# Graph layer with edge aggregation, linear attention and top-2 expert feed-forward

A Trainium2 kernel in raw Bass, and a series of changes to it. Each change is traced through the code, then its result is given.

The kernel processes 6272 padded node rows as 49 tiles of 128 in a sequence of blocks, and in each block the engines run their own instruction streams ordered by semaphores. The first block normalizes `x`, transposes it through `psA` and multiplies by `wn`, storing `xnT_d` and `support_d`. The second block runs 49 trips; each loads one tile into the single buffer `xk`, forms keys and values in `psA`, adds their products into `dots`, and handles four groups of gathered edges by one-hot matmuls into `psB[0]` that the vector engine adds to `acc`. Later blocks add the attention and self terms, choose two experts per row, scatter rows to expert slots, run the expert layers and combine the results. Helpers such as `over_tiles`, `over_tiles_lagged` and `over_slots` walk tiles over two buffer halves, and many semaphores receive starting increments so that first uses pass.

## The inputs

The reference program's inputs, by name, type and shape:

~~~text
x: float32 [6250, 256]
src: int32 [200000]
dst: int32 [200000]
edge_weight: float32 [200000]
L0_gnn_W_self: float32 [256, 256]
L0_gnn_W_neighbor: float32 [256, 256]
L0_gnn_bias: float32 [256]
L0_mix_w_qkv: float32 [1536, 256]
L0_mix_w_out: float32 [256, 512]
L0_mix_b_out: float32 [256]
L0_ffn_Wg: float32 [8, 256]
L0_ffn_bg: float32 [8]
L0_ffn_W1: float32 [8, 1024, 256]
L0_ffn_b1: float32 [8, 1024]
L0_ffn_W2: float32 [8, 256, 1024]
L0_ffn_b2: float32 [8, 256]
~~~

## The kernel

This version passes the check below. Parts that the changes do not touch are left out, as marked.

~~~python
import numpy as np
import concourse.bass as bass
from concourse import mybir
from contextlib import ExitStack
F32 = mybir.dt.float32
I32 = mybir.dt.int32
ALU = mybir.AluOpType
ACT = mybir.ActivationFunctionType
AX = mybir.AxisListType
P = 128
NODES = 6250
TILES = -(-NODES // P)
ROWS = TILES * P
D = 256
KD = D // P
EDGES = 200000
GT = 8
RING = 4
GROUPS = RING * -(-EDGES // (P * GT * RING))
ECOLS = GROUPS * GT
HEADS, DH = 8, 64
INNER = HEADS * DH
PAIRS = INNER // P
E, H = 8, 1024
HJ = H // P
TOPK = 2
SLOT_TILES = 2 * -(-((ROWS * TOPK + E * (P - 1)) // P) // 2)
LEAST_TILES = ROWS * TOPK // P
EPS = 1e-5
assert TILES % 2 == 1
HALF = TILES // 2
# ... lines 32 to 36 left out
class Arena:
    def __init__(self, tensor):
        self.tensor, self.at = tensor, 0
    def take(self, *shape, dtype=F32):
        n = int(np.prod(shape))
        view = self.tensor[:, self.at:self.at + n]
        self.at += n
        if dtype != F32:
            view = view.bitcast(dtype)
        if len(shape) == 2:
            view = view.rearrange("p (a b) -> p a b", a=shape[0])
        elif len(shape) == 3:
            view = view.rearrange("p (a b c) -> p a b c", a=shape[0], b=shape[1])
        return view
class Tile:
    def __init__(self, t, s, uses):
        self.t, self.s, self.uses = t, s, uses
def over_tiles(eng, body):
    body(Tile(0, 0, 0))
    body(Tile(1, 1, 0))
    with eng.Fori(1, HALF) as i:
        body(Tile(i * 2, 0, i))
        body(Tile(i * 2 + 1, 1, i))
    body(Tile(TILES - 1, 0, HALF))
def over_tiles_lagged(eng, head, both, tail):
    head(Tile(0, 0, 0))
    both(Tile(1, 1, 0), Tile(0, 0, 0))
    both(Tile(2, 0, 1), Tile(1, 1, 0))
    with eng.Fori(1, HALF) as i:
        both(Tile(i * 2 + 1, 1, i), Tile(i * 2, 0, i))
        both(Tile(i * 2 + 2, 0, i + 1), Tile(i * 2 + 1, 1, i))
    tail(Tile(TILES - 1, 0, HALF))
def wait(eng, semaphore, value):
    if not isinstance(value, int) or value > 0:
        eng.wait_ge(semaphore, value)
class Steps:
    def __init__(self, eng, s):
        self.eng, self.s, self.n = eng, s, 0
    def __call__(self, ins):
        ins.then_inc(self.s, 1)
        self.n += 1
        self.eng.wait_ge(self.s, self.n)
def graph_layer(nc, x, src, dst, ew, w_self, w_nb, gnn_bias, w_q, w_kv, w_o, b_out, w_g, b_g, w_1, b_1, w_2, b_2, out):
    ctx = ExitStack()
    with ctx:
        def sb(name, shape, dt=F32):
            return ctx.enter_context(nc.sbuf_tensor(name, shape, dt))
        def ps(name, cols):
            return ctx.enter_context(nc.psum_tensor(name, [P, cols], F32))
        def sem(name):
            return ctx.enter_context(nc.semaphore(name))
        support_d = nc.dram_tensor("support_d", (ROWS, D), F32).ap()
        xnT_d = nc.dram_tensor("xnT_d", (TILES, P, D), F32).ap()
        x1_d = nc.dram_tensor("x1_d", (ROWS, D), F32).ap()
        xslot_d = nc.dram_tensor("xslot_d", (SLOT_TILES * P, D), F32).ap()
        yslot_d = nc.dram_tensor("yslot_d", (SLOT_TILES * P, D), F32).ap()
# ... lines 93 to 113 left out
        posx = sb("posx", [P, 2, TOPK], I32)
        ttab = sb("ttab", [1, 1 + SLOT_TILES], I32)
        wg = sb("wg", [P, KD, E])
        bg = sb("bg", [P, E])
# ... lines 118 to 127 left out
        G = early.take(RING, GT, D)
        S = early.take(GT, P)
# ... lines 130 to 147 left out
        grow = early.take(6, GROUPS)
        zrow = early.take(7, D)
        assert early.at <= big.shape[1], early.at
        GH = GROUPS // 2
        psA = [ps(f"psA{i}", 512) for i in range(2)]
        psB = [ps(f"psB{i}", 512) for i in range(2)]
        psC = [ps(f"psC{i}", 512) for i in range(2)]
        psD = ps("psD", 512)
        psE = ps("psE", 512)
        passed = sem("passed")
        def wait_apart(eng, *waits):
            for w, v in waits:
                wait(eng, w, v)
            if any(not isinstance(v, int) for _, v in waits):
                eng.sem_inc(passed, 1)
        def within(v, low, high):
            return nc.s_assert_within(v, low, high, skip_runtime_bounds_check_because="it follows from the tables")
        def flat(v):
            return v.rearrange("p k n -> p (k n)")
        def per_head(v):
            return v.rearrange("p (h e) -> p h e", e=DH)
        def moments(step):
            me, ve, mo, vo = (st[:, :, i] for i in (1, 2, 4, 5))
            step(nc.vector.tensor_tensor(tmpa, me, mo, ALU.add))
            step(nc.vector.tensor_scalar(mean, tmpa, 0.5, None, ALU.mult))
            step(nc.vector.tensor_tensor(tmpb, me, mo, ALU.subtract))
            step(nc.vector.tensor_tensor(tmpa, tmpb, tmpb, ALU.mult))
# ... lines 175 to 187 left out
        sup_out = [sem(f"sup_out{s}") for s in range(2)]
        with nc.Block() as block:
            @block.sync
            def _(sp):
                sp.dma_start(dsti, dst).then_inc(e_in, 16)
                for c in range(7):
                    sp.dma_start(acc[:, 7 * c:7 * c + 7, :], rows(x)[:, 7 * c:7 * c + 7, :]).then_inc(x_in[c], 16)
                sp.dma_start(wn, w_nb.rearrange("(k p) d -> p k d", p=P)).then_inc(w_in, 16)
                sp.wait_ge(zeroed, 1)
                xz = rows(xslot_d)
                zs = list(range(0, SLOT_TILES, 7))
                for z in zs:
                    n = min(7, SLOT_TILES - z)
                    sp.dma_start(xz[:, z:z + n, :], zrow[:, 0:n, :]).then_inc(xs_zero, 16)
                for z in range(LEAST_TILES, SLOT_TILES, 7):
                    n = min(7, SLOT_TILES - z)
                    sp.dma_start(rows(yslot_d)[:, z:z + n, :], zrow[:, 0:n, :]).then_inc(xs_zero, 16)
                    zs.append(z)
                def store(c):
                    sp.wait_ge(xT_ready, c.t + 3)
                    sp.dma_start(xnT_d[bass.ds(c.t, 1), :, :].rearrange("a p d -> (a p) d"),
                                 flat(xT[:, c.s, :, :])).then_inc(xT_out[c.s], 16)
                    sp.wait_ge(sup_ready, c.t + 3)
                    sp.dma_start(support_d[bass.ds(c.t * P, P), :], sup[:, c.s, :]).then_inc(sup_out[c.s], 16)
                over_tiles(sp, store)
                sp.wait_ge(xs_zero, 16 * len(zs))
                for o in (xT_out, sup_out):
                    sp.wait_ge(o[0], 16 * (HALF + 1))
                    sp.wait_ge(o[1], 16 * HALF)
            @block.gpsimd
            def _(pool):
                nc.gpsimd.memset(ident[:, :], 0.0).then_inc(k_done, 1)
                nc.gpsimd.memset(before[:, :], 1.0).then_inc(k_done, 1)
                nc.gpsimd.memset(ones[:, :], 1.0).then_inc(k_done, 1)
                nc.gpsimd.memset(epsc[:, :], EPS).then_inc(k_done, 1)
                nc.gpsimd.memset(zrow, 0.0).then_inc(zeroed, 1)
                nc.gpsimd.iota(iota_i[:, :], pattern=[[1, P]], base=0, channel_multiplier=0).then_inc(k_done, 1)
                pool.wait_ge(k_done, 5)
                nc.gpsimd.affine_select(out=ident[:, :], in_=ident[:, :], compare_op=ALU.not_equal, fill=1.0,
                                        base=0, pattern=[[-1, P]], channel_multiplier=1).then_inc(k_done, 1)
                nc.gpsimd.affine_select(out=before[:, :], in_=before[:, :], compare_op=ALU.is_ge, fill=0.0,
                                        base=-1, pattern=[[1, P]], channel_multiplier=-1).then_inc(k_done, 1)
                nc.gpsimd.tensor_copy(iota[:, :], iota_i[:, :]).then_inc(k_done, 1)
                nc.gpsimd.tensor_copy(blockno[:, :], iota_i[:, 0:TILES]).then_inc(k_done, 1)
                pool.wait_ge(k_done, 9)
                nc.gpsimd.tensor_scalar(iota8[:, :], iota[:, 0:E], -float(E), None, ALU.add).then_inc(k_done, 1)
                pool.wait_ge(k_done, 10)
            @block.scalar
            def _(act):
                act.dma_start(bias[:, :], gnn_bias.partition_broadcast(P)).then_inc(b_in, 16)
                act.dma_start(bias2[:, :], b_out.partition_broadcast(P)).then_inc(b_in, 16)
                act.sem_inc(xT_ready, 2)
                act.wait_ge(k_done, 10)
                act.wait_ge(stats1, 1)
                nc.scalar.activation(std, var, ACT.Sqrt, bias=epsc[:, :], scale=1.0).then_inc(std1, 1)
                def evacuate(c):
                    wait_apart(act,
                               (xn_read, c.t + 3),
                               (xT_out[c.s], c.uses * 16),
                               (sup_mm, c.t + 1))
                    nc.scalar.activation(flat(xT[:, c.s, :, :]), psA[c.s][:, 0:D], ACT.Copy).then_inc(xT_ready, 1)
                over_tiles(act, evacuate)
            @block.vector
            def _(dve):
# ... lines 252 to 285 left out
                for c in range(7):
                    dve.wait_ge(x_in[c], 16)
                    with dve.Fori(7 * c, 7 * c + 7) as t:
                        nc.vector.bn_stats(st[:, t, :], acc[:, t, :]).then_inc(v1b, 1)
                dve.wait_ge(v1b, TILES)
# ... lines 291 to 300 left out
                def take_support(c):
                    wait_apart(dve,
                               (sup_mm, c.t + 3),
                               (sup_out[c.s], c.uses * 16))
                    nc.vector.tensor_copy(sup[:, c.s, :], psB[c.s][:, 0:D]).then_inc(sup_ready, 1)
                def both(c, b):
                    norm(c)
                    take_support(b)
                over_tiles_lagged(dve, norm, both, take_support)
            @block.tensor
            def _(pe):
                pe.wait_ge(k_done, 10)
                pe.sem_inc(xn_read, 2)
                pe.sem_inc(sup_mm, 2)
                pe.wait_ge(rng_cols, 1)
                for q, v in enumerate((gmin, gmin, gmax, gmax)):
                    half = v[:, (q % 2) * GH:(q % 2 + 1) * GH]
                    last = nc.tensor.transpose(psB[0][0:GH, q * P:(q + 1) * P], half, ident[:, :])
                last.then_inc(rng_T, 1)
                pe.wait_ge(rng_red, 1)
                for q in range(4):
                    last = nc.tensor.matmul(psB[1][0:1, q * GH:(q + 1) * GH], gcol[0:GH, q:q + 1],
                                            ident[0:GH, 0:GH], start=True, stop=True)
                last.then_inc(rng_row, 1)
                pe.wait_ge(w_in, 16)
                def turn(c):
                    pe.wait_ge(xn_ready, c.t + 1)
                    pe.wait_ge(xT_ready, c.t + 1)
                    for k in range(KD):
                        last = nc.tensor.transpose(psA[c.s][:, k * P:(k + 1) * P], xn[:, c.s, k * P:(k + 1) * P],
                                                   ident[:, :])
                    last.then_inc(xn_read, 1)
                def support(c):
                    pe.wait_ge(xT_ready, c.t + 3)
                    pe.wait_ge(sup_ready, c.t + 1)
                    for k in range(KD):
                        last = nc.tensor.matmul(psB[c.s][:, 0:D], xT[:, c.s, k, :], wn[:, k, :],
                                                start=(k == 0), stop=(k == KD - 1))
                    last.then_inc(sup_mm, 1)
                def both(c, b):
                    turn(c)
                    support(b)
                over_tiles_lagged(pe, turn, both, support)
        ed_in, kw_in, xk_in = sem("ed_in"), sem("kw_in"), sem("xk_in")
        idx_ready = sem("idx_ready")
        gathered = [sem(f"gathered{s}") for s in range(RING)]
        group_used = sem("group_used")
        v2, v2k, wm_ready, s_ready, s_used, ps_free = (sem(n) for n in (
            "v2", "v2k", "wm_ready", "s_ready", "s_used", "ps_free"))
        kv_w, kv_mm, kv_sq, kv_std, kvn_ready, dots_mm, dots_added = (sem(n) for n in (
            "kv_w", "kv_mm", "kv_sq", "kv_std", "kvn_ready", "dots_mm", "dots_added"))
        with nc.Block() as block:
            @block.sync
            def _(sp):
                sp.dma_start(srcs, src).then_inc(ed_in, 16)
                sp.dma_start(wts, ew).then_inc(ed_in, 16)
                sp.dma_start(wkv, w_kv.rearrange("(k p) d -> p k d", p=P)).then_inc(kw_in, 16)
                with sp.Fori(0, TILES) as i:
                    sp.wait_ge(kv_mm, i + 1)
                    sp.dma_start(flat(xk), xnT_d[bass.ds(i, 1), :, :].rearrange("a p d -> (a p) d")).then_inc(xk_in, 16)
                sp.wait_ge(xk_in, 16 * TILES)
            @block.gpsimd
            def _(pool):
                pool.wait_ge(ed_in, 32)
                with pool.Fori(0, GROUPS // RING) as i:
                    for s in range(RING):
                        g = i * RING + s
                        wait_apart(pool, (group_used, g + 1))
                        nc.gpsimd.tensor_copy(idxs[:, s, :], srcs[:, bass.ds(g * GT, GT)]).then_inc(idx_ready, 1)
                        wait_apart(pool, (idx_ready, g + 1))
                        for t in range(GT):
                            nc.gpsimd.indirect_dma_start(
                                out=G[:, s, t, :], out_offset=None, in_=support_d,
                                in_offset=bass.IndirectOffsetOnAxis(ap=idxs[:, s, t:t + 1], axis=0),
                            ).then_inc(gathered[s], 16)
            @block.scalar
            def _(act):
                with act.Fori(0, TILES) as i:
                    wait_apart(act,
                               (kv_mm, i + 2),
                               (v2k, i * 2 + 1))
                    for c in range(2):
                        nc.scalar.activation(sq[:, c * INNER:(c + 1) * INNER], psA[c][:, :], ACT.Square).then_inc(kv_sq, 1)
                    act.wait_ge(v2k, i * 2 + 2)
                    nc.scalar.activation(kvs[:, 1, :], kvs[:, 0, :], ACT.Sqrt, bias=epsc[:, :],
                                         scale=1.0 / DH).then_inc(kv_std, 1)
            @block.vector
            def _(dve):
                step = Steps(dve, v2)
                dve.sem_inc(group_used, RING)
                dve.sem_inc(s_used, GT)
                for free in (ps_free, v2k, dots_added, kvn_ready):
                    dve.sem_inc(free, 1)
                dve.wait_ge(kw_in, 16)
                for k in range(KD):
                    w = per_head(wkv[:, k, :])
                    step(nc.vector.tensor_reduce(wmean[:, k, :], w, AX.X, ALU.add))
                    step(nc.vector.tensor_scalar(wmean[:, k, :], wmean[:, k, :], 1.0 / DH, None, ALU.mult))
                    step(nc.vector.tensor_tensor(w, w, wmean[:, k, :].unsqueeze(2).to_broadcast([P, 2 * HEADS, DH]),
                                                 ALU.subtract))
                step(nc.vector.memset(dots, 0.0))
                dve.sem_inc(kv_w, 1)
                dve.wait_ge(ed_in, 32)
                def group(i, s):
                    g = i * RING + s
                    first = dve.value_load(gtab[0:1, 0, bass.ds(g, 1)], min_val=0, max_val=GROUPS * TILES)
                    end = dve.value_load(gtab[0:1, 1, bass.ds(g, 1)], min_val=1, max_val=GROUPS * TILES)
                    block0 = dve.value_load(gtab[0:1, 2, bass.ds(g, 1)], min_val=0, max_val=TILES - 1)
                    cols = bass.ds(g * GT, GT)
                    with dve.Fori(first, end) as n:
                        b = within(dve.snap(n - first + block0), 0, TILES - 1)
                        nc.vector.scalar_tensor_tensor(
                            out=wm, in0=dblk[:, cols], scalar=blockno[:, bass.ds(b, 1)],
                            in1=wts[:, cols], op0=ALU.is_equal, op1=ALU.mult).then_inc(wm_ready, 1)
                        dve.wait_ge(wm_ready, n + 1)
                        for t in range(GT):
                            dve.wait_ge(s_used, n * GT + t + 1)
                            nc.vector.tensor_scalar(
                                S[:, t, :], iota[:, :], dloc[:, bass.ds(g * GT + t, 1)], wm[:, t:t + 1],
                                ALU.is_equal, ALU.mult).then_inc(s_ready, 1)
                        dve.wait_ge(s_used, n * GT + 2 * GT)
                        dve.wait_ge(ps_free, n + 1)
                        nc.vector.tensor_tensor(acc[:, b, :], acc[:, b, :], psB[0][:, 0:D], ALU.add).then_inc(ps_free, 1)
                    dve.sem_inc(group_used, 1)
                with dve.Fori(0, GROUPS // RING) as i:
                    dve.wait_ge(kv_sq, i * 2 + 2)
                    nc.vector.tensor_reduce(kvs[:, 0, :], per_head(sq), AX.X, ALU.add).then_inc(v2k, 1)
                    dve.wait_ge(kv_std, i + 1)
                    nc.vector.reciprocal(kvs[:, 2, :], kvs[:, 1, :]).then_inc(v2k, 1)
                    dve.wait_ge(v2k, i * 2 + 3)
                    dve.wait_ge(dots_mm, i + 1)
                    for c in range(2):
                        nc.vector.tensor_tensor(
                            per_head(kvn[:, c * INNER:(c + 1) * INNER]), per_head(psA[c][:, :]),
                            kvs[:, 2, c * HEADS:(c + 1) * HEADS].unsqueeze(2).to_broadcast([P, HEADS, DH]),
                            ALU.mult).then_inc(kvn_ready, 1)
                    group(i, 0)
                    dve.wait_ge(dots_mm, i + 2)
                    dve.wait_ge(dots_added, i + 1)
                    nc.vector.tensor_tensor(flat(dots), flat(dots), psC[0][:, :], ALU.add).then_inc(dots_added, 1)
                    for s in range(1, RING):
                        group(i, s)
            @block.tensor
            def _(pe):
                pe.sem_inc(kv_mm, 1)
                pe.sem_inc(dots_mm, 1)
                pe.wait_ge(kv_w, 1)
                def group(i, s):
                    g = i * RING + s
                    first = pe.value_load(gtab[0:1, 0, bass.ds(g, 1)], min_val=0, max_val=GROUPS * TILES)
                    end = pe.value_load(gtab[0:1, 1, bass.ds(g, 1)], min_val=1, max_val=GROUPS * TILES)
                    wait_apart(pe, (gathered[s], i * (16 * GT) + 16 * GT))
                    with pe.Fori(first, end) as n:
                        pe.wait_ge(ps_free, n + 1)
                        for t in range(GT):
                            pe.wait_ge(s_ready, n * GT + t + 1)
                            nc.tensor.matmul(psB[0][:, 0:D], S[:, t, :], G[:, s, t, :],
                                             start=(t == 0), stop=(t == GT - 1)).then_inc(s_used, 1)
                with pe.Fori(0, GROUPS // RING) as i:
                    pe.wait_ge(xk_in, i * 16 + 16)
                    pe.wait_ge(kvn_ready, i * 2 + 1)
                    for c in range(2):
                        for k in range(KD):
                            last = nc.tensor.matmul(psA[c][:, :], xk[:, k, :], wkv[:, k, c * INNER:(c + 1) * INNER],
                                                    start=(k == 0), stop=(k == KD - 1))
                    last.then_inc(kv_mm, 1)
                    group(i, 0)
                    pe.wait_ge(kvn_ready, i * 2 + 3)
                    pe.wait_ge(dots_added, i + 1)
                    for h in range(PAIRS):
                        cols = slice(h * P, (h + 1) * P)
                        last = nc.tensor.matmul(psC[0][:, cols], kvn[:, INNER + h * P:INNER + (h + 1) * P],
                                                kvn[:, cols], start=True, stop=True)
                    last.then_inc(dots_mm, 1)
                    for s in range(1, RING):
                        group(i, s)
        m_in, masked, dwo_mm, dwo_ready, m_mm, m_ready = (sem(n) for n in (
            "m_in", "masked", "dwo_mm", "dwo_ready", "m_mm", "m_ready"))
        v3, v3b, v3c = sem("v3"), sem("v3b"), sem("v3c")
        xl_in = [sem(f"xl_in{s}") for s in range(2)]
        x1_mm, x1_add = sem("x1_mm"), sem("x1_add")
# ... lines 482 to 486 left out
        TE = (TILES, E)
# ... lines 488 to 490 left out
        te_i = route.take(E, dtype=I32)
        trow = route.take(2, SLOT_TILES)
        nt_i = route.take(4, dtype=I32)
        posf = route.take(TILES)
        assert route.at <= 5 * ECOLS + RING * GT * D
        with nc.Block() as block:
            @block.sync
            def _(sp):
                sp.dma_start(wo, w_o.rearrange("(k p) d -> p k d", p=P)).then_inc(m_in, 16)
                sp.dma_start(wq, w_q.rearrange("(k p) d -> p k d", p=P)).then_inc(m_in, 16)
                sp.dma_start(ws, w_self.rearrange("(k p) d -> p k d", p=P)).then_inc(m_in, 16)
                sp.dma_start(wg[:, :, :], w_g.rearrange("(k p) e -> p k e", p=P)).then_inc(m_in, 16)
                sp.dma_start(bg[:, :], b_g.partition_broadcast(P)).then_inc(m_in, 16)
                sp.dma_start(b1T[:, :], b_1).then_inc(m_in, 16)
                def load(c):
                    sp.wait_ge(x1_mm, c.t + 1)
                    sp.dma_start(flat(xT[:, c.s, :, :]),
                                 xnT_d[bass.ds(c.t, 1), :, :].rearrange("a p d -> (a p) d")).then_inc(xl_in[c.s], 16)
                over_tiles(sp, load)
                sp.wait_ge(stats3, 1)
                for c in range(7):
                    sp.dma_start(rows(x1_d)[:, 7 * c:7 * c + 7, :], acc[:, 7 * c:7 * c + 7, :]).then_inc(x1_out, 16)
                sp.wait_ge(x1_out, 16 * 7)
            @block.scalar
            def _(act):
                act.sem_inc(xT3_ready, 2)
                act.wait_ge(stats3, 1)
                nc.scalar.activation(std, var, ACT.Sqrt, bias=epsc[:, :], scale=1.0).then_inc(std3, 1)
                def evacuate(c):
                    wait_apart(act,
                               (xn3_read, c.t + 3),
                               (gate_mm, c.t + 1))
                    nc.scalar.activation(flat(xT[:, c.s, :, :]), psA[c.s][:, 0:D], ACT.Copy).then_inc(xT3_ready, 1)
                over_tiles(act, evacuate)
                act.wait_ge(gap, 1)
                nc.scalar.activation(gexp, gapv, ACT.Exp).then_inc(gap_exp, 1)
            @block.vector
            def _(dve):
# ... lines 529 to 542 left out
                def add(c):
                    dve.wait_ge(x1_mm, c.t + 3)
                    nc.vector.tensor_tensor(acc[:, c.t, :], acc[:, c.t, :], psC[c.s][:, 0:D], ALU.add).then_inc(x1_add, 1)
                def stats(c):
                    wait_apart(dve, (x1_add, c.t + 3))
                    nc.vector.bn_stats(st[:, c.t, :], acc[:, c.t, :]).then_inc(v3b, 1)
                def both(c, b):
                    add(c)
                    stats(b)
                dve.sem_inc(x1_add, 2)
                over_tiles_lagged(dve, add, both, stats)
                dve.wait_ge(v3b, TILES)
                moments(step)
# ... lines 556 to 558 left out
                def norm(c):
                    dve.wait_ge(xn3_read, c.t + 1)
                    nc.vector.tensor_scalar(xn[:, c.s, :], acc[:, c.t, :], mean[:, bass.ds(c.t, 1)],
                                            rstd[:, bass.ds(c.t, 1)], ALU.subtract, ALU.mult).then_inc(xn3_ready, 1)
                over_tiles(dve, norm)
                dve.wait_ge(gate_mm, TILES + 2)
                def by_expert(v):
                    return v.unsqueeze(1).to_broadcast([P, *TE])
                def by_tile(v):
                    return v.unsqueeze(2).to_broadcast([P, *TE])
# ... lines 569 to 624 left out
            def _(pe):
                pe.sem_inc(x1_mm, 2)
                pe.sem_inc(xn3_read, 2)
                pe.sem_inc(gate_mm, 2)
                pe.wait_ge(m_in, 96)
                pe.wait_ge(masked, 1)
                for h in range(PAIRS):
                    last = nc.tensor.matmul(psA[h // 2][:, (h % 2) * D:(h % 2 + 1) * D], dots[:, h, :], wo[:, h, :],
                                            start=True, stop=True)
                last.then_inc(dwo_mm, 1)
                pe.wait_ge(dwo_ready, 1)
                for c in range(KD):
                    for h in range(PAIRS):
                        last = nc.tensor.matmul(psB[c][:, 0:D], wq[:, h, c * P:(c + 1) * P], dwo[:, h, :],
                                                start=(h == 0), stop=(h == PAIRS - 1))
                last.then_inc(m_mm, 1)
                pe.wait_ge(m_ready, 1)
                def product(c):
                    pe.wait_ge(xl_in[c.s], c.uses * 16 + 16)
                    pe.wait_ge(x1_add, c.t + 1)
                    for k in range(KD):
                        last = nc.tensor.matmul(psC[c.s][:, 0:D], xT[:, c.s, k, :], mtot[:, k, :],
                                                start=(k == 0), stop=(k == KD - 1))
                    last.then_inc(x1_mm, 1)
                over_tiles(pe, product)
                def turn(c):
                    pe.wait_ge(xn3_ready, c.t + 1)
                    pe.wait_ge(xT3_ready, c.t + 1)
                    for k in range(KD):
                        last = nc.tensor.transpose(psA[c.s][:, k * P:(k + 1) * P], xn[:, c.s, k * P:(k + 1) * P],
                                                   ident[:, :])
                    last.then_inc(xn3_read, 1)
                def gate(c):
                    pe.wait_ge(xT3_ready, c.t + 3)
                    for k in range(KD):
                        last = nc.tensor.matmul(psE[:, bass.ds(c.t * E, E)], xT[:, c.s, k, :], wg[:, k, :],
                                                start=(k == 0), stop=(k == KD - 1))
                    last.then_inc(gate_mm, 1)
                def both(c, b):
                    turn(c)
                    gate(b)
                over_tiles_lagged(pe, turn, both, gate)
                pe.wait_ge(chosen, 1)
                nc.tensor.matmul(psC[0][:, 0:TILES * E], before[:, :], flat(both_), start=True, stop=True)
                nc.tensor.matmul(psC[1][:, 0:TILES * E], ones[:, :], flat(both_), start=True, stop=True).then_inc(counted, 1)
        late = Arena(big)
        w1 = late.take(E * KD, H)
        w2 = late.take(E * HJ, D)
        ew_in = sem("ew_in")
        row_ready, row_free = sem("row_ready"), [sem(f"row_free{s}") for s in range(2)]
        with nc.Block() as block:
            @block.sync
            def _(sp):
                for e in range(E):
                    sp.dma_start(w1[:, e * KD:(e + 1) * KD, :],
                                 w_1[e, :, :].rearrange("(k p) h -> p k h", p=P)).then_inc(ew_in, 16)
                    sp.dma_start(w2[:, e * HJ:(e + 1) * HJ, :],
                                 w_2[e, :, :].rearrange("(j p) d -> p j d", p=P)).then_inc(ew_in, 16)
                sp.wait_ge(ew_in, 16 * 2 * E)
            @block.vector
            def _(dve):
                def norm(c):
                    wait_apart(dve, (row_free[c.s], c.uses * (16 * TOPK)))
                    for k in range(TOPK):
                        nc.vector.tensor_copy(posx[:, c.s, k:k + 1], pos[:, k, bass.ds(c.t, 1)]).then_inc(row_ready, 1)
                    nc.vector.tensor_scalar(xn[:, c.s, :], acc[:, c.t, :], mean[:, bass.ds(c.t, 1)],
                                            rstd[:, bass.ds(c.t, 1)], ALU.subtract, ALU.mult).then_inc(row_ready, 1)
                over_tiles(dve, norm)
            @block.gpsimd
            def _(pool):
                def scatter(c):
                    wait_apart(pool, (row_ready, c.t * 3 + 3))
                    for k in range(TOPK):
                        nc.gpsimd.indirect_dma_start(
                            out=xslot_d, out_offset=bass.IndirectOffsetOnAxis(ap=posx[:, c.s, k:k + 1], axis=0),
                            in_=xn[:, c.s, :], in_offset=None).then_inc(row_free[c.s], 16)
                over_tiles(pool, scatter)
                pool.wait_ge(row_free[0], 16 * TOPK * (HALF + 1))
                pool.wait_ge(row_free[1], 16 * TOPK * HALF)
        work = Arena(accs)
        hid = work.take(2, H)
        hT = work.take(2, HJ, P)
        b2 = work.take(E, D)
        xs = work.take(2, D)
        xsT = work.take(2, KD, P)
        y = work.take(2, D)
        b2_in = sem("b2_in")
        xs_in = [sem(f"xs_in{s}") for s in range(2)]
        y_out = [sem(f"y_out{s}") for s in range(2)]
        xs_read, xsT_ready, g1_done, hid_ready, hid_read, hT_ready, g2_done, y_ready = (sem(n) for n in (
            "xs_read", "xsT_ready", "g1_done", "hid_ready", "hid_read", "hT_ready", "g2_done", "y_ready"))
        class Slots(Tile):
            pass
        def over_slots(eng, head, both, tail):
            m = eng.value_load(ttab[0:1, 0:1], min_val=LEAST_TILES // 2 - 1, max_val=SLOT_TILES // 2 - 1)
            head(Tile(0, 0, 0))
            both(Tile(1, 1, 0), Tile(0, 0, 0), True)
            both(Tile(2, 0, 1), Tile(1, 1, 0), True)
            with eng.Fori(1, m) as i:
                both(Tile(i * 2 + 1, 1, i), Tile(i * 2, 0, i), True)
                both(Tile(i * 2 + 2, 0, i + 1), Tile(i * 2 + 1, 1, i), True)
            both(Tile(m * 2 + 1, 1, m), Tile(m * 2, 0, m), False)
            tail(Tile(m * 2 + 1, 1, m))
        with nc.Block() as block:
            @block.sync
            def _(sp):
                sp.dma_start(b2, b_2.partition_broadcast(P)).then_inc(b2_in, 16)
                xr = xslot_d.rearrange("(t p) d -> t p d", p=P)
                yr = yslot_d.rearrange("(t p) d -> t p d", p=P)
                def load(t, s):
                    sp.dma_start(xs[:, s, :], xr[bass.ds(t, 1), :, :].rearrange("a p d -> (a p) d")).then_inc(xs_in[s], 16)
                def store(b):
                    sp.wait_ge(y_ready, b.t + 3)
                    sp.dma_start(yr[bass.ds(b.t, 1), :, :].rearrange("a p d -> (a p) d"), y[:, b.s, :]).then_inc(y_out[b.s], 16)
                def head(c):
                    load(0, 0)
                    load(1, 1)
                def both(c, b, more):
                    if more:
                        sp.wait_ge(xs_read, c.t)
                        load(c.t + 1, b.s)
                    store(b)
                def tail(c):
                    store(c)
                    wait_apart(sp,
                               (y_out[0], c.uses * 16 + 16),
                               (y_out[1], c.uses * 16 + 16))
                over_slots(sp, head, both, tail)
            @block.scalar
            def _(act):
                act.sem_inc(xsT_ready, 2)
                act.sem_inc(hT_ready, 2 * HJ)
                def take_xs(t, s):
                    wait_apart(act,
                               (xs_read, t + 1),
                               (g1_done, t + 1))
                    nc.scalar.activation(flat(xsT[:, s, :, :]), psA[0][:, 0:D], ACT.Copy).then_inc(xsT_ready, 1)
                def relu(b):
                    e = act.value_load(ttab[0:1, bass.ds(b.t + 1, 1)], min_val=0, max_val=E - 1)
                    wait_apart(act,
                               (hid_read, b.t + 3),
                               (g2_done, b.t + 1))
                    for j in range(HJ):
                        nc.scalar.activation(hT[:, b.s, j, :], psB[j // 4][:, (j % 4) * P:(j % 4 + 1) * P], ACT.Relu,
                                             bias=b1T[:, bass.ds(e * HJ + j, 1)]).then_inc(hT_ready, 1)
                def head(c):
                    take_xs(0, 0)
                    take_xs(1, 1)
                def both(c, b, more):
                    relu(b)
                    if more:
                        take_xs(c.t + 1, b.s)
                over_slots(act, head, both, relu)
            @block.vector
            def _(dve):
                dve.sem_inc(hid_ready, 2 * 2)
                dve.sem_inc(y_ready, 2)
                dve.wait_ge(b2_in, 16)
                def take_hidden(c):
                    wait_apart(dve,
                               (g1_done, c.t + 3),
                               (hid_read, c.t + 1))
                    for i in range(2):
                        nc.vector.tensor_copy(hid[:, c.s, i * 512:(i + 1) * 512], psC[i][:, :]).then_inc(hid_ready, 1)
                def take_y(b):
                    e = dve.value_load(ttab[0:1, bass.ds(b.t + 1, 1)], min_val=0, max_val=E - 1)
                    dve.wait_ge(g2_done, b.t + 3)
                    wait(dve, y_out[b.s], b.uses * 16)
                    nc.vector.tensor_tensor(y[:, b.s, :], (psD, psE)[b.s][:, 0:D], b2[:, e, :], ALU.add).then_inc(y_ready, 1)
                def both(c, b, more):
                    take_hidden(c)
                    take_y(b)
                over_slots(dve, take_hidden, both, take_y)
            @block.tensor
            def _(pe):
                pe.sem_inc(g1_done, 2)
                pe.sem_inc(g2_done, 2)
                pe.sem_inc(hid_read, 2)
                def turn_x(t, s, uses):
                    pe.wait_ge(xs_in[s], uses * 16 + 16)
                    pe.wait_ge(xsT_ready, t + 2)
                    for k in range(KD):
                        last = nc.tensor.transpose(psA[0][:, k * P:(k + 1) * P], xs[:, s, k * P:(k + 1) * P], ident[:, :])
                    last.then_inc(xs_read, 1)
                def first(c):
                    e = pe.value_load(ttab[0:1, bass.ds(c.t + 1, 1)], min_val=0, max_val=E - 1)
                    pe.wait_ge(xsT_ready, c.t + 3)
                    pe.wait_ge(hid_ready, c.t * 2 + 4)
# ... lines 813 to 825 left out
                def second(b):
                    e = pe.value_load(ttab[0:1, bass.ds(b.t + 1, 1)], min_val=0, max_val=E - 1)
                    pe.wait_ge(hT_ready, b.t * HJ + 3 * HJ)
                    pe.wait_ge(y_ready, b.t + 1)
# ... lines 830 to 833 left out
                def head(c):
                    turn_x(0, 0, 0)
                    turn_x(1, 1, 0)
                    first(c)
                def both(c, b, more):
                    turn_hidden(b)
                    first(c)
                    if more:
                        turn_x(c.t + 1, b.s, b.uses + 1)
                    second(b)
                def tail(c):
                    turn_hidden(c)
                    second(c)
                over_slots(pe, head, both, tail)
        last_ = Arena(accs)
        x1r = last_.take(2, D)
# ... lines 850 to 852 left out
        y_in = [sem(f"y_in{s}") for s in range(2)]
        o_out = [sem(f"o_out{s}") for s in range(2)]
        pos_ready, o_half, o_ready = sem("pos_ready"), sem("o_half"), sem("o_ready")
        with nc.Block() as block:
            @block.sync
            def _(sp):
                def head(c):
                    sp.dma_start(x1r[:, c.s, :], x1_d[bass.ds(c.t * P, P), :]).then_inc(x1_in[c.s], 16)
                def store(b):
                    sp.wait_ge(o_ready, b.t + 3)
                    sp.dma_start(out[bass.ds(b.t * P, P), :], osum[:, b.s, :]).then_inc(o_out[b.s], 16)
                def both(c, b):
                    sp.wait_ge(o_ready, c.t + 1)
                    head(c)
                    store(b)
                over_tiles_lagged(sp, head, both, store)
                sp.wait_ge(o_out[0], 16 * (HALF + 1))
                sp.wait_ge(o_out[1], 16 * HALF)
            @block.gpsimd
            def _(pool):
                def gather(c):
                    wait_apart(pool, (o_ready, c.t + 1))
                    for k in range(TOPK):
                        nc.gpsimd.tensor_copy(posx[:, c.s, k:k + 1], pos[:, k, bass.ds(c.t, 1)]).then_inc(pos_ready, 1)
                    wait_apart(pool, (pos_ready, c.t * 2 + 2))
                    for k in range(TOPK):
                        nc.gpsimd.indirect_dma_start(
                            out=yk[:, c.s * TOPK + k, :], out_offset=None, in_=yslot_d,
                            in_offset=bass.IndirectOffsetOnAxis(ap=posx[:, c.s, k:k + 1], axis=0),
                        ).then_inc(y_in[c.s], 16)
                over_tiles(pool, gather)
            @block.vector
            def _(dve):
                dve.sem_inc(o_ready, 2)
                def combine(c):
                    dve.wait_ge(x1_in[c.s], c.uses * 16 + 16)
                    dve.wait_ge(y_in[c.s], c.uses * 32 + 32)
                    wait(dve, o_out[c.s], c.uses * 16)
                    nc.vector.scalar_tensor_tensor(
                        out=osum[:, c.s, :], in0=yk[:, c.s * TOPK, :], scalar=p1[:, bass.ds(c.t, 1)],
                        in1=x1r[:, c.s, :], op0=ALU.mult, op1=ALU.add).then_inc(o_half, 1)
                    dve.wait_ge(o_half, c.t + 1)
                    nc.vector.scalar_tensor_tensor(
                        out=osum[:, c.s, :], in0=yk[:, c.s * TOPK + 1, :], scalar=p2[:, bass.ds(c.t, 1)],
                        in1=osum[:, c.s, :], op0=ALU.mult, op1=ALU.add).then_inc(o_ready, 1)
                over_tiles(dve, combine)
def kernel(**a):
    import concourse.bacc as bacc
    from concourse.bass_utils import run_bass_kernel_spmd
    def np_(name):
        return np.ascontiguousarray(np.asarray(a[name]))
    def padded(v, n, value=0):
        return np.concatenate([v, np.full((n - len(v), *v.shape[1:]), value, v.dtype)])
    def edge_cols(v):
        return np.ascontiguousarray(v.reshape(ECOLS, P).T)
# ... lines 908 to 928 left out
    args = [nc.dram_tensor(n, v.shape, mybir.dt.from_np(v.dtype), kind="ExternalInput").ap() for n, v in arrays.items()]
    out = nc.dram_tensor("out", (ROWS, D), F32, kind="ExternalOutput").ap()
# ... lines 931 to 934 left out
~~~

## The check

Each version is built for the chip and then run in the instruction-level simulator with its race detector on. The run must end, and the outputs must be finite and agree with the reference within bounds. A version can fail by a data race (a PSUM bank conflict among them), a semaphore race, a deadlock, NaN or inf, wrong values, a read of memory that it has not written, or a refusal by the build. The simulator fills memory that was never written with NaN and refuses most reads of bytes that still belong to an earlier tile.

## Change 1, to the kernel above

~~~diff
--- before.py
+++ after.py
@@ -451,14 +451,14 @@
                     end = pe.value_load(gtab[0:1, 1, bass.ds(g, 1)], min_val=1, max_val=GROUPS * TILES)
                     wait_apart(pe, (gathered[s], i * (16 * GT) + 16 * GT))
                     with pe.Fori(first, end) as n:
-                        pe.wait_ge(ps_free, n + 1)
+                        pe.wait_ge(ps_free, n)
                         for t in range(GT):
                             pe.wait_ge(s_ready, n * GT + t + 1)
                             nc.tensor.matmul(psB[0][:, 0:D], S[:, t, :], G[:, s, t, :],
                                              start=(t == 0), stop=(t == GT - 1)).then_inc(s_used, 1)
                 with pe.Fori(0, GROUPS // RING) as i:
                     pe.wait_ge(xk_in, i * 16 + 16)
-                    pe.wait_ge(kvn_ready, i * 2 + 1)
+                    pe.wait_ge(kvn_ready, i * 2)
                     for c in range(2):
                         for k in range(KD):
                             last = nc.tensor.matmul(psA[c][:, :], xk[:, k, :], wkv[:, k, c * INNER:(c + 1) * INNER],
~~~

In the second block, the tensor engine's loops wait for one count less on `ps_free` before the edge matmuls into `psB[0]` and on `kvn_ready` before the matmuls into `psA`. Two things are to be checked: whether the vector add of pass `n - 1` has read `psB[0]` before pass `n` writes it, and whether both `kvn` multiplies have read `psA` before the next tile's matmuls overwrite it.

`ps_free` starts at 1 and each vector add into `acc` raises it by 1, so it reads n + 1 after the add of pass n - 1; `pe.wait_ge(ps_free, n)` names only pass n - 2. The tensor engine next meets `pe.wait_ge(s_ready, n * GT + t + 1)`. Count 8n + 1 comes from the first `S` of pass n, which follows `dve.wait_ge(wm_ready, n + 1)`, hence the completed `wm` product of that pass. That product stands behind the add of pass n - 1 in the vector queue. The Trainium skill, page "PSUM — Partial Sum Buffer", calls the VectorE queue strict FIFO and says that an engine-attached update fires on instruction completion, so the completed product covers the add ahead of it. `psB[0]` has therefore been read.

`kvn_ready` starts at 1 and gains 2 per tile, so both multiplies of tile i - 1 make 2i + 1. The lowered wait, 2i, leaves the one on `psA[1]` open. But in trip i - 1 the tensor engine already passed `pe.wait_ge(kvn_ready, i * 2 + 3)`, there 2(i - 1) + 3 = 2i + 1. Both reads are over; at i = 0 no multiply precedes.

Verdict: it passes the check.

Result: the version passed the check.

## Change 2, on top of change 1

~~~diff
--- before.py
+++ after.py
@@ -157,9 +157,8 @@
         passed = sem("passed")
         def wait_apart(eng, *waits):
             for w, v in waits:
-                wait(eng, w, v)
-            if any(not isinstance(v, int) for _, v in waits):
-                eng.sem_inc(passed, 1)
+                eng.wait_ge(w, v)
+            eng.sem_inc(passed, 1)
         def within(v, low, high):
             return nc.s_assert_within(v, low, high, skip_runtime_bounds_check_because="it follows from the tables")
         def flat(v):
@@ -356,7 +355,7 @@
                 sp.dma_start(wts, ew).then_inc(ed_in, 16)
                 sp.dma_start(wkv, w_kv.rearrange("(k p) d -> p k d", p=P)).then_inc(kw_in, 16)
                 with sp.Fori(0, TILES) as i:
-                    sp.wait_ge(kv_mm, i + 1)
+                    sp.wait_ge(kv_mm, i)
                     sp.dma_start(flat(xk), xnT_d[bass.ds(i, 1), :, :].rearrange("a p d -> (a p) d")).then_inc(xk_in, 16)
                 sp.wait_ge(xk_in, 16 * TILES)
             @block.gpsimd
@@ -377,11 +376,11 @@
             def _(act):
                 with act.Fori(0, TILES) as i:
                     wait_apart(act,
-                               (kv_mm, i + 2),
-                               (v2k, i * 2 + 1))
+                               (kv_mm, i + 1),
+                               (v2k, i * 2))
                     for c in range(2):
                         nc.scalar.activation(sq[:, c * INNER:(c + 1) * INNER], psA[c][:, :], ACT.Square).then_inc(kv_sq, 1)
-                    act.wait_ge(v2k, i * 2 + 2)
+                    act.wait_ge(v2k, i * 2 + 1)
                     nc.scalar.activation(kvs[:, 1, :], kvs[:, 0, :], ACT.Sqrt, bias=epsc[:, :],
                                          scale=1.0 / DH).then_inc(kv_std, 1)
             @block.vector
@@ -389,8 +388,6 @@
                 step = Steps(dve, v2)
                 dve.sem_inc(group_used, RING)
                 dve.sem_inc(s_used, GT)
-                for free in (ps_free, v2k, dots_added, kvn_ready):
-                    dve.sem_inc(free, 1)
                 dve.wait_ge(kw_in, 16)
                 for k in range(KD):
                     w = per_head(wkv[:, k, :])
@@ -419,7 +416,7 @@
                                 S[:, t, :], iota[:, :], dloc[:, bass.ds(g * GT + t, 1)], wm[:, t:t + 1],
                                 ALU.is_equal, ALU.mult).then_inc(s_ready, 1)
                         dve.wait_ge(s_used, n * GT + 2 * GT)
-                        dve.wait_ge(ps_free, n + 1)
+                        dve.wait_ge(ps_free, n)
                         nc.vector.tensor_tensor(acc[:, b, :], acc[:, b, :], psB[0][:, 0:D], ALU.add).then_inc(ps_free, 1)
                     dve.sem_inc(group_used, 1)
                 with dve.Fori(0, GROUPS // RING) as i:
@@ -427,23 +424,21 @@
                     nc.vector.tensor_reduce(kvs[:, 0, :], per_head(sq), AX.X, ALU.add).then_inc(v2k, 1)
                     dve.wait_ge(kv_std, i + 1)
                     nc.vector.reciprocal(kvs[:, 2, :], kvs[:, 1, :]).then_inc(v2k, 1)
-                    dve.wait_ge(v2k, i * 2 + 3)
-                    dve.wait_ge(dots_mm, i + 1)
+                    dve.wait_ge(v2k, i * 2 + 2)
+                    dve.wait_ge(dots_mm, i)
                     for c in range(2):
                         nc.vector.tensor_tensor(
                             per_head(kvn[:, c * INNER:(c + 1) * INNER]), per_head(psA[c][:, :]),
                             kvs[:, 2, c * HEADS:(c + 1) * HEADS].unsqueeze(2).to_broadcast([P, HEADS, DH]),
                             ALU.mult).then_inc(kvn_ready, 1)
                     group(i, 0)
-                    dve.wait_ge(dots_mm, i + 2)
-                    dve.wait_ge(dots_added, i + 1)
+                    dve.wait_ge(dots_mm, i + 1)
+                    dve.wait_ge(dots_added, i)
                     nc.vector.tensor_tensor(flat(dots), flat(dots), psC[0][:, :], ALU.add).then_inc(dots_added, 1)
                     for s in range(1, RING):
                         group(i, s)
             @block.tensor
             def _(pe):
-                pe.sem_inc(kv_mm, 1)
-                pe.sem_inc(dots_mm, 1)
                 pe.wait_ge(kv_w, 1)
                 def group(i, s):
                     g = i * RING + s
@@ -465,8 +460,8 @@
                                                     start=(k == 0), stop=(k == KD - 1))
                     last.then_inc(kv_mm, 1)
                     group(i, 0)
-                    pe.wait_ge(kvn_ready, i * 2 + 3)
-                    pe.wait_ge(dots_added, i + 1)
+                    pe.wait_ge(kvn_ready, i * 2 + 2)
+                    pe.wait_ge(dots_added, i)
                     for h in range(PAIRS):
                         cols = slice(h * P, (h + 1) * P)
                         last = nc.tensor.matmul(psC[0][:, cols], kvn[:, INNER + h * P:INNER + (h + 1) * P],
@@ -716,11 +711,9 @@
         class Slots(Tile):
             pass
         def over_slots(eng, head, both, tail):
-            m = eng.value_load(ttab[0:1, 0:1], min_val=LEAST_TILES // 2 - 1, max_val=SLOT_TILES // 2 - 1)
+            m = eng.value_load(ttab[0:1, 0:1], min_val=1, max_val=SLOT_TILES // 2 - 1)
             head(Tile(0, 0, 0))
-            both(Tile(1, 1, 0), Tile(0, 0, 0), True)
-            both(Tile(2, 0, 1), Tile(1, 1, 0), True)
-            with eng.Fori(1, m) as i:
+            with eng.Fori(0, m) as i:
                 both(Tile(i * 2 + 1, 1, i), Tile(i * 2, 0, i), True)
                 both(Tile(i * 2 + 2, 0, i + 1), Tile(i * 2 + 1, 1, i), True)
             both(Tile(m * 2 + 1, 1, m), Tile(m * 2, 0, m), False)
@@ -789,7 +782,7 @@
                 def take_y(b):
                     e = dve.value_load(ttab[0:1, bass.ds(b.t + 1, 1)], min_val=0, max_val=E - 1)
                     dve.wait_ge(g2_done, b.t + 3)
-                    wait(dve, y_out[b.s], b.uses * 16)
+                    dve.wait_ge(y_out[b.s], b.uses * 16)
                     nc.vector.tensor_tensor(y[:, b.s, :], (psD, psE)[b.s][:, 0:D], b2[:, e, :], ALU.add).then_inc(y_ready, 1)
                 def both(c, b, more):
                     take_hidden(c)
@@ -887,7 +880,7 @@
                 def combine(c):
                     dve.wait_ge(x1_in[c.s], c.uses * 16 + 16)
                     dve.wait_ge(y_in[c.s], c.uses * 32 + 32)
-                    wait(dve, o_out[c.s], c.uses * 16)
+                    dve.wait_ge(o_out[c.s], c.uses * 16)
                     nc.vector.scalar_tensor_tensor(
                         out=osum[:, c.s, :], in0=yk[:, c.s * TOPK, :], scalar=p1[:, bass.ds(c.t, 1)],
                         in1=x1r[:, c.s, :], op0=ALU.mult, op1=ALU.add).then_inc(o_half, 1)
~~~

The change removes six of the second block's starting increments and lowers the matching waits, makes `wait_apart` and two other waits unconditional, and folds the peeled steps of `over_slots` into its loop. Two things are to be checked: whether every wait on `ps_free`, `v2k`, `dots_added`, `kvn_ready`, `kv_mm` and `dots_mm` names the completion its buffer needs, and whether waits for zero on `xT_out`, `y_out` and `o_out` pass at once.

All six counts now start at 0. Add n brings `ps_free` to n + 1, so both engines' waits for n name add n - 1. `v2k` gains 2 per tile: 2i means tile i - 1's reciprocal has read `kvs`, 2i + 1 tile i's reduce, 2i + 2 its reciprocal. `kvn_ready` is 2i after tile i - 1's multiplies and 2i + 2 after tile i's. `kv_mm` at i frees `xk`; at i + 1 `psA` holds tile i. `dots_mm` at i frees `kvn`, at i + 1 `psC[0]` is filled, and `dots_added` at i frees `psC[0]`. Each wait names the completion its buffer needs.

`evacuate` asks `xT_out` for 0 on the two peeled tiles, and `combine` asks `o_out` for 0 there. In `over_slots`, i = 0 gives the pairs (1, 0) and (2, 1) that were peeled, with `y_out` asked for 0. Counts that only rise from 0 meet these at once. The lower bound of `m`, 1 instead of 48, only widens the accepted range.

Verdict: it passes the check.

Result: the version passed the check.

## Change 3, to the kernel above

~~~diff
--- before.py
+++ after.py
@@ -377,7 +377,7 @@
             def _(act):
                 with act.Fori(0, TILES) as i:
                     wait_apart(act,
-                               (kv_mm, i + 2),
+                               (kv_mm, i + 1),
                                (v2k, i * 2 + 1))
                     for c in range(2):
                         nc.scalar.activation(sq[:, c * INNER:(c + 1) * INNER], psA[c][:, :], ACT.Square).then_inc(kv_sq, 1)
~~~

The scalar engine's wait on `kv_mm` before the `ACT.Square` activations in the second block is lowered from `i + 2` to `i + 1`. Two things are to be checked: whether the activations into `sq` read `psA` only after tile `i`'s matmuls have finished, and whether the vector multiplies into `kvn`, which reach those matmuls through `kv_sq` and `kv_std`, also read `psA` only after them.

`pe.sem_inc(kv_mm, 1)` starts the count at 1, and tile i's matmuls bring it to i + 2. The value i + 1 belongs to tile i - 1, and at i = 0 the starting increment alone gives it. The other condition, `(v2k, i * 2 + 1)`, is then 1, given by `dve.sem_inc(free, 1)` ahead of `dve.wait_ge(kw_in, 16)`. The tensor engine meanwhile stands at `pe.wait_ge(kv_w, 1)` until `wkv` has arrived and its means are subtracted. So `ACT.Square` with c = 0 reads `psA[0][:, :]`, 512 columns, before any matmul of this block. In the first block the tensor engine's `turn` wrote only columns 0 to 255 of it. Columns 256 to 511 were never written.

The multiplies into `kvn` wait for `kv_sq`, `kv_std`, `v2k` and `dots_mm`; none of these waits names `kv_mm`. Their order after tile i's matmuls came only through the scalar engine's wait, so it is lost as well. That second fault is met later, because `kv_sq` must first reach 2. The first activation already reads unwritten PSUM.

Verdict: it reads memory that it has not written, or goes out of bounds.

Result: the version read memory that it had not written, or went out of bounds.

~~~text
RuntimeError: Attempt to read data for psum tensor psA0 (id: 1) accessed memory that's partially uninitialized
~~~

## Change 4, on top of change 2

~~~diff
--- before.py
+++ after.py
@@ -52,23 +52,16 @@
     def __init__(self, t, s, uses):
         self.t, self.s, self.uses = t, s, uses
 def over_tiles(eng, body):
-    body(Tile(0, 0, 0))
-    body(Tile(1, 1, 0))
-    with eng.Fori(1, HALF) as i:
+    with eng.Fori(0, HALF) as i:
         body(Tile(i * 2, 0, i))
         body(Tile(i * 2 + 1, 1, i))
     body(Tile(TILES - 1, 0, HALF))
 def over_tiles_lagged(eng, head, both, tail):
     head(Tile(0, 0, 0))
-    both(Tile(1, 1, 0), Tile(0, 0, 0))
-    both(Tile(2, 0, 1), Tile(1, 1, 0))
-    with eng.Fori(1, HALF) as i:
+    with eng.Fori(0, HALF) as i:
         both(Tile(i * 2 + 1, 1, i), Tile(i * 2, 0, i))
         both(Tile(i * 2 + 2, 0, i + 1), Tile(i * 2 + 1, 1, i))
     tail(Tile(TILES - 1, 0, HALF))
-def wait(eng, semaphore, value):
-    if not isinstance(value, int) or value > 0:
-        eng.wait_ge(semaphore, value)
 class Steps:
     def __init__(self, eng, s):
         self.eng, self.s, self.n = eng, s, 0
~~~

The change folds the peeled first tiles of `over_tiles` and `over_tiles_lagged` into loops that start at 0, and deletes the helper `wait`. Two things are to be checked: whether both functions still give every engine the same sequence of `t`, `s` and `uses`, and whether no call of `wait` remains and each wait at `i` equal to 0 asks for a count that is reached.

`HALF` is 24. At i = 0, `over_tiles` calls `body` with (t, s, uses) of (0, 0, 0) and (1, 1, 0), exactly the deleted calls; i = 1 to 23 covers tiles 2 to 47 and the last call tile 48. At i = 0, `over_tiles_lagged` calls `both` with tiles (1, 0) and (2, 1), where tile 2 has slot 0 and uses i + 1 = 1, as the deleted lines had. Its i = 23 ends with (48, 47). The sequences are unchanged on every engine.

In the version it starts from, `wait_apart` issues `eng.wait_ge(w, v)`, and `take_y` and `combine` call `dve.wait_ge`, so these former callers no longer use `wait`. At i = 0, `c.uses * 16` asks 0 of `xT_out`, `sup_out` and `o_out`, and `row_free` is asked for 0 too; counts that only rise meet that. For tile 0 `evacuate` wants `xn_read` 3, which is the starting 2 plus `turn`, and `sup_mm` 1 of a starting 2. `support` wants `xT_ready` 3, which is 2 plus that evacuation.

Verdict: it passes the check.

Result: the version passed the check.

## Change 5, to the kernel above

~~~diff
--- before.py
+++ after.py
@@ -157,9 +157,8 @@
         passed = sem("passed")
         def wait_apart(eng, *waits):
             for w, v in waits:
-                wait(eng, w, v)
-            if any(not isinstance(v, int) for _, v in waits):
-                eng.sem_inc(passed, 1)
+                eng.wait_ge(w, v)
+            eng.sem_inc(passed, 1)
         def within(v, low, high):
             return nc.s_assert_within(v, low, high, skip_runtime_bounds_check_because="it follows from the tables")
         def flat(v):
@@ -356,7 +355,7 @@
                 sp.dma_start(wts, ew).then_inc(ed_in, 16)
                 sp.dma_start(wkv, w_kv.rearrange("(k p) d -> p k d", p=P)).then_inc(kw_in, 16)
                 with sp.Fori(0, TILES) as i:
-                    sp.wait_ge(kv_mm, i + 1)
+                    sp.wait_ge(kv_mm, i)
                     sp.dma_start(flat(xk), xnT_d[bass.ds(i, 1), :, :].rearrange("a p d -> (a p) d")).then_inc(xk_in, 16)
                 sp.wait_ge(xk_in, 16 * TILES)
             @block.gpsimd
~~~

`wait_apart` now issues every wait, zero included, and always increments `passed`, and the sync engine's wait on `kv_mm` before loading `xk` is lowered from `i + 1` to `i`. Two things are to be checked: whether waits for zero in `wait_apart`, such as that on `xT_out`, pass at once, and whether the load of tile `i` overwrites `xk` only after tile `i - 1`'s matmuls have read it.

In `evacuate`, `(xT_out[c.s], c.uses * 16)` is a constant 0 for tiles 0 and 1. `xT_out` only rises from 0, so the wait that is now issued passes at once, and `eng.sem_inc(passed, 1)` only raises a count. This place holds.

`pe.sem_inc(kv_mm, 1)` still starts `kv_mm` at 1, and tile i's matmuls bring it to i + 2. A load that waits for i therefore follows tile i - 2's matmuls, while every load writes the one buffer `xk`. Load 0 asks for 0; load 1 asks for 1, which the starting increment supplies. The sync engine thus issues load 1 with nothing that tells it load 0 has raised `xk_in` to 16. The Trainium skill, page "DMA: Bandwidth & Descriptors", states that data descriptors carry no barrier, so a later one may finish its write first. Two writes of `xk` are unordered.

Load 1 can also overwrite `xk` under tile 0's matmuls. That is met later, since those matmuls wait for `kv_w` and `xk_in`, and load 1 for neither.

Verdict: it fails with a data race.

Result: the version failed with a data race.

~~~text
RaceCondition: Single-core race (core 0)
WRITE(big) without proper synchronization with prior op WRITE(big) that updates xk_in to 16, but this WRITE only waited on xk_in >= 0. Both are SDMA packets (numbered per (queue, engine) ring, over the whole run, in the order their producers registered them): prior is packets on HWDGE queue of SP (qSPDynamicHW) engines 0,1,2,3,4,5,6,7,8,9,10,11,12,13,14,15 (#128 on engine 0); current is packets on HWDGE queue of SP (qSPDynamicHW) engines 0,1,2,3,4,5,6,7,8,9,10,11,12,13,14,15 (#129 on engine 0): same ring (engine 0), but no packet from #128 up to (not including) #129 carries DMB or WB, and a bi [cut]
[cut]
~~~

## Change 6, to the kernel above

~~~diff
--- before.py
+++ after.py
@@ -52,9 +52,7 @@
     def __init__(self, t, s, uses):
         self.t, self.s, self.uses = t, s, uses
 def over_tiles(eng, body):
-    body(Tile(0, 0, 0))
-    body(Tile(1, 1, 0))
-    with eng.Fori(1, HALF) as i:
+    with eng.Fori(0, HALF) as i:
         body(Tile(i * 2, 0, i))
         body(Tile(i * 2 + 1, 1, i))
     body(Tile(TILES - 1, 0, HALF))
~~~

`over_tiles` no longer peels its first two tiles, and its loop starts at 0 instead of 1, while `over_tiles_lagged` keeps its peeled steps. Two things are to be checked: whether engines that use `over_tiles` still match those that use `over_tiles_lagged` in tile, slot and semaphore count, and whether the register-valued waits for zero on `xT_out`, `row_free` and `o_out` pass in the first iteration.

`HALF` is 24. With i = 0 the loop calls `body` for (0, 0, 0) and (1, 1, 0), then continues to tile 47 and ends with tile 48. `over_tiles_lagged` gives tile 0 to `head` and then the pairs (1, 0), (2, 1) and so on, so both helpers put tile t in slot t mod 2 with t // 2 earlier uses. Counts hang on t alone: `evacuate` wants `xn_read` t + 3, and the tensor engine starts it at 2 and adds 1 per `turn`. `support` wants `xT_ready` t + 3, started at 2 with 1 per evacuation. The engines match.

In the loop `uses` is the register `i`, so `isinstance(value, int)` is false and `wait` issues the wait. At i = 0 it asks 0 of `xT_out`, `row_free` and `o_out`, and counts that only rise from 0 meet that at once. At i = 1 it asks for 16, 32 and 16: one store, two scatters with `TOPK` 2, and one store from the slot about to be rewritten. `passed` merely gains extra increments.

Verdict: it passes the check.

Result: the version passed the check.
